# A change to a kernel

A Trainium2 kernel in Tile for eight cores. Each change is traced through the code before it is run; then its result is given, and at the end why.

## The inputs

From the reference program:

~~~python
kernel_name = 'mk_seq_preln_d2_jaxref_r8_e19150'
~~~

The reference program's inputs, by name, type and shape, before any split over the cores:

~~~text
L0_attn_x: bfloat16 [4, 1024, 128]
L0_attn_W_qkv: bfloat16 [384, 128]
L0_attn_W_out: bfloat16 [128, 128]
L0_ffn_w_freq_real: bfloat16 [128, 128]
L0_ffn_w_freq_imag: bfloat16 [128, 128]
L0_ffn_bias: bfloat16 [128]
L1_attn_Wq: bfloat16 [8, 8]
L1_attn_Wk: bfloat16 [8, 8]
L1_attn_Wv: bfloat16 [8, 8]
L1_attn_Wu: bfloat16 [128, 128]
L1_attn_bu: bfloat16 [128]
L1_ffn_wg1: bfloat16 [128, 32]
L1_ffn_bg1: bfloat16 [32]
L1_ffn_wg2: bfloat16 [32, 8]
L1_ffn_w_in: bfloat16 [8, 128, 256]
L1_ffn_w_out: bfloat16 [8, 256, 128]
~~~

## The kernel

This version passes the check below. Parts that the changes do not touch are left out, as marked.

~~~python
import ml_dtypes
import numpy as np
import concourse.bass as bass
from concourse import mybir
from concourse.libnrt import (
    PhysicalAddress,
    get_dma_mask_from_physical,
    logical_to_physical_core_id,
)
BF = mybir.dt.bfloat16
F32 = mybir.dt.float32
ACTF = mybir.ActivationFunctionType
ALU = mybir.AluOpType
AX = mybir.AxisListType
POOL = mybir.EngineType.Pool
EPS = 1e-5
NODE = 128
BIG = 3.3e38
SAFE = 1e30
def input_shard_spec():
    return {}
def _consts():
    p = np.arange(128)
    ident = np.eye(128, dtype=np.float32)
    block = (p[:, None] // 8 == p[None, :] // 8).astype(np.float32)
    head = (p[:, None] // 8 == np.arange(16)[None, :]).astype(np.float32)
    rep = np.zeros((128, 128), np.float32)
    rep[:8] = (np.arange(8)[:, None] == (p[None, :] % 8)).astype(np.float32)
    cb = np.concatenate([ident, block, rep, head], axis=1).astype(ml_dtypes.bfloat16)
    ang = 2 * np.pi * ((p[:, None] * p[None, :]) % 128) / 128.0
    c, s = np.cos(ang), np.sin(ang)
    cf = np.concatenate([c, s, -s], axis=1).astype(np.float32)
    bm = np.where(np.arange(1920)[None, :] - 896 <= p[:, None], 0.0, -BIG)
    mk = np.zeros((2, 128, 64), np.float32)
    q = np.arange(64)
    for h in range(2):
        mk[h, :64] = q[:, None] <= q[None, :]
        mk[h, 64:] = q[:, None] <= q[None, :] - 1 + h
    return cb, cf, (mk * BIG).astype(ml_dtypes.bfloat16), bm.astype(ml_dtypes.bfloat16)
def kernel(tc, ins, outs):
    nc = tc.nc
    out = outs[0]
    cb_np, cf_np, mk_np, bm_np = _consts()
    cb_d = nc.inline_tensor(cb_np, name="own_cb")
    cf_d = nc.inline_tensor(cf_np, name="own_cf")
    mk_d = nc.inline_tensor(mk_np, name="own_mk")
    bm_d = nc.inline_tensor(bm_np, name="own_bm")
    pid = nc.sync.partition_id()
    par = nc.sync.snap(pid % 2)
    bat = nc.sync.snap(pid // 2)
    with (
        tc.sbuf_pool(name="keep", bufs=1) as kp,
        tc.sbuf_pool(name="work", bufs=3) as wp,
        tc.sbuf_pool(name="probs", bufs=6) as pp,
        tc.psum_pool(name="sps", bufs=3) as sps,
        tc.psum_pool(name="ops", bufs=1) as ops,
    ):
        def keep(shape, dt, name):
            return kp.tile(shape, dt, name=name)
        xv = ins["L0_attn_x"].rearrange("b (m p two) d -> b two p m d", p=128, two=2)
        X = keep([128, 2, 4, 128], BF, "X")
        cb = keep([128, 400], BF, "cb")
        wqkv = keep([128, 3, 128], BF, "wqkv")
        mk = keep([128, 64], BF, "mk")
        def xload(src, m0, m1):
            side = par if src == 0 else 1 - par
            nc.sync.dma_start(
                out=X[:, src, m0:m1, :],
                in_=xv[bass.ds(bat, 1), bass.ds(side, 1), :, m0:m1, :].rearrange("b t p m d -> p (b t m) d"),
            )
        xload(0, 0, 1)
        xload(1, 0, 1)
        nc.scalar.dma_start(out=cb[:], in_=cb_d[:, :])
        nc.scalar.dma_start(out=wqkv[:], in_=ins["L0_attn_W_qkv"].rearrange("(t o) c -> o t c", t=3))
        xload(0, 1, 4)
        xload(1, 1, 4)
        nc.sync.dma_start(out=mk[:], in_=mk_d[bass.ds(par, 1), :, :].rearrange("t p q -> p (t q)"))
        wo2 = keep([128, 2, 128], BF, "wo2")
        nc.scalar.dma_start(out=wo2[:, 0, :], in_=ins["L0_attn_W_out"][:, :])
        nc.scalar.dma_start(out=wo2[:, 1, :], in_=ins["L1_attn_Wu"][:, :])
        cf = keep([128, 3, 128], F32, "cf")
        nc.sync.dma_start(out=cf[:], in_=cf_d[:, :].rearrange("p (t q) -> p t q", t=3))
        wf = keep([128, 2, 128], BF, "wf")
        nc.sync.dma_start(out=wf[:, 0, :], in_=ins["L0_ffn_w_freq_real"][:, :])
        nc.sync.dma_start(out=wf[:, 1, :], in_=ins["L0_ffn_w_freq_imag"][:, :])
        w8 = keep([8, 3, 8], BF, "w8")
        for i, n in enumerate(("Wq", "Wk", "Wv")):
            nc.sync.dma_start(out=w8[:, i, :], in_=ins["L1_attn_" + n][:, :])
        brow = keep([128, 2, 128], BF, "brow")
        for i, n in enumerate(("L0_ffn_bias", "L1_attn_bu")):
            nc.sync.dma_start(out=brow[:, i, :], in_=ins[n][:].partition_broadcast(128))
        wg1 = keep([128, 32], BF, "wg1")
        bg1 = keep([32, 1], BF, "bg1")
        wg2 = keep([32, 8], BF, "wg2")
        nc.sync.dma_start(out=wg1[:], in_=ins["L1_ffn_wg1"][:, :])
        nc.sync.dma_start(out=bg1[:], in_=ins["L1_ffn_bg1"][:].unsqueeze(1))
        nc.sync.dma_start(out=wg2[:], in_=ins["L1_ffn_wg2"][:, :])
        win = keep([128, 8, 256], BF, "win")
        wout = keep([128, 8, 2, 128], BF, "wout")
        nc.sync.dma_start(out=win[:], in_=ins["L1_ffn_w_in"].rearrange("e d h -> d e h"))
        nc.sync.dma_start(out=wout[:], in_=ins["L1_ffn_w_out"].rearrange("e (t h) d -> h e t d", t=2))
        ident = cb[:, 0:128]
        blockm = cb[:, 128:256]
        rep8 = cb[0:8, 256:384]
        headm = cb[:, 384:400]
        G = [keep([128, 4, 2, 130 if m == 0 else 128], BF, f"G{m}") for m in range(4)]
        R = [keep([128, 128], BF, f"R{m}") for m in range(4)]
        accs = keep([128, 8, 16], F32, "accs")
        flag = keep([1, 1], mybir.dt.int32, "flag")
        ones = keep([128, 1], BF, "ones")
        nc.gpsimd.memset(ones[:], 1.0)
        nhalf = keep([128, 2], F32, "nhalf")
        nc.gpsimd.memset(nhalf[:], -0.5)
        VA = [[keep([128, 2, 16, 9], BF, f"VA{l}{m}") for m in range(4)] for l in range(2)]
        PB = [keep([128, 16, 128], BF, f"PB{i}") for i in range(2)]
        for m in range(4):
            nc.gpsimd.memset(VA[0][m][:, :, :, 8:9], 1.0)
        for i in range(2):
            nc.gpsimd.memset(PB[i][:, :, 0:64], 0.0)
        for m in range(4):
            nc.gpsimd.memset(VA[1][m][:, :, :, 8:9], 1.0)
        hm = keep([128, 16, 128], BF, "hm")
        nc.scalar.copy(hm[:], headm.unsqueeze(2).broadcast_to([128, 16, 128]))
        wt = keep([128, 5, 128], BF, "wt")
        Mx = keep([128, 128], BF, "Mx")
        bd = keep([128, 3, 128], BF, "bd")
        KT = [[keep([128, 256], BF, f"KT{l}{m}") for m in range(4)] for l in range(2)]
        QM = [[keep([128, 16, 128], BF, f"QM{l}{m}") for m in range(4)] for l in range(2)]
        XT = [[keep([128, 2, 2, 64], BF, f"XT{l}{m}") for m in range(4)] for l in range(2)]
        XS = [keep([128, 128], BF, f"XS{m}") for m in range(4)]
        XT3 = keep([128, 4, 128], BF, "XT3")
        O = ops.tile([128, 2, 16, 9], F32, name="O")
        X2 = [keep([128, 128], F32, f"x2b{m}") for m in range(4)]
        X3 = [keep([128, 128], F32, f"x3_{m}") for m in range(4)]
        GT = keep([128, 4, 8], F32, "GT")
        slow = [False]
        last_exp = [None]
        AUX = ops.tile([128, 512], F32, name="AUX")
        turn = [0]
        lane = [None]
        def aux(off, width, shape, dt):
            ap = AUX[0 : shape[0], off : off + width]
            if dt == BF:
                ap = ap.bitcast(BF)
            ap = ap[:, 0 : int(np.prod(shape[1:]))]
            return ap if len(shape) == 2 else ap.rearrange("p (a b) -> p a b", b=shape[2])
        def mk1(shape, dt, name):
            return aux(0, 256, shape, dt)
        def ms1(shape, dt, name):
            if lane[0] is None:
                turn[0] ^= 1
            return aux(256 + 128 * (turn[0] if lane[0] is None else lane[0]), 128, shape, dt)
        def ln_stats(xs):
            n = len(xs)
            st = wp.tile([128, n, 6], F32, tag=f"st{n}", name="st")
            ag = wp.tile([128, n, 2], F32, tag=f"ag{n}", bufs=4, name="ag")
            for i, x in enumerate(xs):
                nc.vector.bn_stats(st[:, i, :], x)
            for i in range(n):
                nc.vector.bn_aggr(ag[:, i, :], st[:, i, :])
            ve = wp.tile([128, n], F32, tag=f"ve{n}", name="ve")
            nc.vector.tensor_scalar_add(ve[:], ag[:, :, 1], EPS)
            rs = wp.tile([128, n], F32, tag=f"rs{n}", bufs=4, name="rs")
            nc.gpsimd.tensor_tensor(rs[:], ve[:], nhalf[:, 0:n], ALU.pow)
            return ag, rs
        def ln_apply(xs, outs_, ag, rs):
            for i, (x, o) in enumerate(zip(xs, outs_)):
                nc.vector.tensor_scalar(
                    o, x, ag[:, i, 0:1], rs[:, i : i + 1], op0=ALU.subtract, op1=ALU.mult
                )
        def layernorm(xs, outs_):
            ln_apply(xs, outs_, *ln_stats(xs))
        held = [False]
        def take_mk():
            if held[0]:
                return False
            held[0] = True
            return True
        def give_mk():
            held[0] = False
        def qkv(l, m, first=False):
            xt = XT[l][m]
            wq, wk, wv = [(wt if l == 0 else bd)[:, i, :] for i in range(3)]
            while not take_mk():
                yield
                yield
            kp_ = mk1([128, 256], F32, "kk")
            qp = ms1([128, 128], F32, "qq")
            nc.tensor.matmul(
                qp[:].rearrange("p (a b) -> p a b", a=2), lhsT=wq, rhs=xt[:, :, 0, :], start=True, stop=True
            )
            nc.tensor.matmul(kp_[:], lhsT=wk, rhs=xt[:].rearrange("p a b c -> p (a b c)"), start=True, stop=True)
            yield
            qs = wp.tile([128, 128], BF, tag="qs", name="qs")
            nc.vector.tensor_copy(qs[:], qp[:])
            (nc.scalar.copy if first else nc.vector.tensor_copy)(KT[l][m][:], kp_[:])
            give_mk()
            def mask(a, b):
                nc.vector.tensor_tensor(
                    QM[l][m][:, a:b, :], qs[:].unsqueeze(1).broadcast_to([128, b - a, 128]), hm[:, a:b, :], ALU.mult
                )
            if first:
                mask(0, 8)
            yield
            while not take_mk():
                yield
                yield
            pv = mk1([128, 2, 128], F32, "vv")
            for half in range(2):
                nc.tensor.matmul(
                    pv[:, half, :], lhsT=xt[:, half, :, :].rearrange("p b c -> p (b c)"), rhs=wv, start=True, stop=True
                )
            yield
            if not first:
                mask(0, 8)
            (nc.scalar.copy if first else nc.vector.tensor_copy)(
                VA[l][m][:, :, :, 0:8], pv[:].rearrange("p a (h d) -> p a h d", d=8)
            )
            give_mk()
            if first:
                mask(8, 16)
            yield
            yield
            if not first:
                mask(8, 16)
            yield
        def prep0(m, first=False):
            xn = wp.tile([128, 2, 128], BF, tag="xn0", bufs=4, name="xn0")
            xs = [X[:, s, m, :] for s in range(2)]
            ag, rs = ln_stats(xs)
            yield
            yield
            ln_apply(xs, [xn[:, s, :] for s in range(2)], ag, rs)
            yield
            tp = ms1([128, 2, 128], BF, "tpx")
            for s in range(2):
                nc.tensor.transpose(tp[:, s, :], xn[:, s, :], ident)
            yield
            nc.vector.tensor_copy(
                XT[0][m][:].rearrange("p a s c -> p s a c"), tp[:].rearrange("p s (a c) -> p s a c", a=2)
            )
            yield
            yield from qkv(0, m, first)
        def out_weights():
            yield
            tp = ms1([128, 2, 128], BF, "tpw2")
            for i in range(2):
                nc.tensor.transpose(tp[:, i, :], wo2[:, i, :], ident)
            yield
            nc.vector.tensor_copy(wt[:, 3:5, :], tp[:])
            yield
        def freq_weights():
            wff = keep([128, 2, 128], F32, "wff")
            nc.gpsimd.tensor_copy(wff[:], wf[:])
            yield
            yield
            yield
            while not take_mk():
                yield
                yield
            ab = mk1([128, 2, 128], F32, "ab")
            nc.tensor.matmul(ab[:, 0, :], lhsT=wff[:, 0, :], rhs=cf[:, 0, :], start=True, stop=False)
            nc.tensor.matmul(ab[:, 0, :], lhsT=wff[:, 1, :], rhs=cf[:, 1, :], start=False, stop=True)
            nc.tensor.matmul(ab[:, 1, :], lhsT=wff[:, 1, :], rhs=cf[:, 0, :], start=True, stop=False)
            nc.tensor.matmul(ab[:, 1, :], lhsT=wff[:, 0, :], rhs=cf[:, 2, :], start=False, stop=True)
            yield
            abs_ = keep([128, 2, 128], F32, "abs_")
            nc.vector.tensor_copy(abs_[:], ab[:])
            give_mk()
            yield
            mm = ms1([128, 128], F32, "mm")
            nc.tensor.matmul(mm[:], lhsT=abs_[:, 0, :], rhs=cf[:, 0, :], start=True, stop=False)
            nc.tensor.matmul(mm[:], lhsT=abs_[:, 1, :], rhs=cf[:, 2, :], start=False, stop=True)
            yield
            nc.vector.tensor_scalar_mul(Mx[:], mm[:], 1.0 / 128)
            yield
        def bd_weights():
            t1s = keep([8, 3, 128], BF, "t1s")
            for i0, n in ((0, 1), (1, 1), (2, 1)):
                yield
                t1 = ms1([8, n, 128], F32, "t1")
                for i in range(n):
                    nc.tensor.matmul(t1[:, i, :], lhsT=w8[:, i0 + i, :], rhs=rep8, start=True, stop=True)
                yield
                nc.vector.tensor_copy(t1s[:, i0 : i0 + n, :], t1[:])
            for i0, n in ((0, 1), (1, 1), (2, 1)):
                yield
                t2 = ms1([128, n, 128], F32, "t2")
                for i in range(n):
                    nc.tensor.matmul(t2[:, i, :], lhsT=rep8, rhs=t1s[:, i0 + i, :], start=True, stop=True)
                yield
                nc.vector.tensor_tensor(
                    bd[:, i0 : i0 + n, :], t2[:], blockm.unsqueeze(1).broadcast_to([128, n, 128]), ALU.mult
                )
            yield
        def transposed(src, dst):
            tp = ms1([128, 128], BF, "tp")
            nc.tensor.transpose(tp[:], src, ident)
            nc.vector.tensor_copy(dst, tp[:])
        def attn_out(o, w, res, dst, slot):
            r = wp.tile([128, 16], F32, tag="r", name="r")
            nc.vector.reciprocal(r[:], o[:, :, 8])
            on = wp.tile([128, 128], BF, tag="on", name="on")
            nc.vector.tensor_tensor(
                on[:].rearrange("p (h d) -> p h d", d=8), o[:, :, 0:8],
                r[:].unsqueeze(2).broadcast_to([128, 16, 8]), ALU.mult,
            )
            yield
            tp = ms1([128, 128], BF, "tp")
            nc.tensor.transpose(tp[:], on[:], ident)
            nc.vector.scalar_tensor_tensor(
                accs[:, slot, :], o[:, :, 8], 0.0, r[:], op0=ALU.max, op1=ALU.max
            )
            yield
            ont = wp.tile([128, 128], BF, tag="ont", name="ont")
            nc.vector.tensor_copy(ont[:], tp[:])
            yield
            pr = ms1([128, 128], F32, "pr")
            nc.tensor.matmul(pr[:], lhsT=ont[:], rhs=w, start=True, stop=True)
            yield
            nc.vector.tensor_tensor(dst, pr[:], res, ALU.add)
        def mid(m):
            x1 = wp.tile([128, 128], F32, tag="x1", name="x1")
            yield from attn_out(O[:, m % 2], wt[:, 3, :], X[:, 0, m, :], x1[:], m)
            ag, rs = ln_stats([x1[:]])
            x1b = wp.tile([128, 128], F32, tag="x1b", name="x1b")
            nc.gpsimd.tensor_tensor(x1b[:], x1[:], brow[:, 0, :], ALU.add)
            yield
            yield
            yield
            yield
            xn = wp.tile([128, 128], BF, tag="xn1", name="xn")
            ln_apply([x1[:]], [xn[:]], ag, rs)
            yield
            tp = ms1([128, 128], BF, "tp")
            nc.tensor.transpose(tp[:], xn[:], ident)
            yield
            xt = wp.tile([128, 128], BF, tag="xt1", name="xt")
            nc.vector.tensor_copy(xt[:], tp[:])
            yield
            pr = ms1([128, 128], F32, "pr")
            nc.tensor.matmul(pr[:], lhsT=xt[:], rhs=Mx[:], start=True, stop=True)
            yield
            x2 = wp.tile([128, 128], F32, tag="x2", name="x2")
            nc.vector.tensor_tensor(x2[:], pr[:], x1b[:], ALU.add)
            ag, rs = ln_stats([x2[:]])
            nc.gpsimd.tensor_tensor(X2[m][:], x2[:], brow[:, 1, :], ALU.add)
            yield
            yield
            yield
            yield
            xn2 = wp.tile([128, 128], BF, tag="xn1", name="xn2")
            ln_apply([x2[:]], [xn2[:]], ag, rs)
            yield
            tp = ms1([128, 128], BF, "tp")
            nc.tensor.transpose(tp[:], xn2[:], ident)
            yield
            nc.vector.tensor_copy(XS[m][:], tp[:])
            send(m, lambda r: R[m][:], XS[m][:], lambda r: r ^ 1)
            nc.gpsimd.tensor_copy(XT[1][m][:, :, 0, :], XS[m][:].rearrange("p (a c) -> p a c", a=2))
            for _ in range(6):
                yield
            nc.vector.tensor_copy(XT[1][m][:, :, 1, :], R[m][:].rearrange("p (a c) -> p a c", a=2))
            yield
            yield from qkv(1, m)
        def post(m):
            yield from attn_out(O[:, m % 2], wt[:, 4, :], X2[m][:], X3[m][:], 4 + m)
            ag, rs = ln_stats([X3[m][:]])
            yield
            if m < 3:
                yield
                yield
                yield
            xn = wp.tile([128, 128], BF, tag="xn1", name="xn")
            ln_apply([X3[m][:]], [xn[:]], ag, rs)
            yield
            tp = ms1([128, 128], BF, "tp")
            nc.tensor.transpose(tp[:], xn[:], ident)
            yield
            nc.vector.tensor_copy(XT3[:, m, :], tp[:])
            yield
# ... lines 382 to 388 left out
        NU = len(units)
        sp_of, p_of = {}, {}
        ready = {}
        gens = {}
        def scores(t):
            l, m, j, hg, lastu = units[t]
            g = gens.get((l, m))
            while g is not None and g not in over:
                fill()
                part()
                part()
            mj, half = j // 2, j % 2
            if not lastu:
                sp = sps.tile([128, 8, 128], F32, tag="sps", name="sp")
                for k in range(2):
                    h0 = 8 * hg + 4 * k
                    nc.tensor.matmul(
                        sp[:, 4 * k : 4 * k + 4, :], lhsT=KT[l][mj][:, 128 * half : 128 * half + 128],
                        rhs=QM[l][m][:, h0 : h0 + 4, :], start=True, stop=True,
                    )
            else:
                sp = sps.tile([128, 16, 64], F32, tag="sps", name="spb")
                for k in range(2):
                    nc.tensor.matmul(
                        sp[:, 8 * k : 8 * k + 8, :], lhsT=KT[l][m][:, 128:256],
                        rhs=QM[l][m][:, 8 * k : 8 * k + 8, 64:128], start=True, stop=True,
                    )
            sp_of[t] = sp
        def expo(t):
            l, m, j, hg, lastu = units[t]
            scale = (8.0 if l == 0 else 128.0) ** -0.5
            if lastu:
                p, dst = PB[m % 2], PB[m % 2][:, :, 64:128]
            else:
                p = pp.tile([128, 8, 128], BF, tag="p", name="p")
                dst = p[:]
            last_exp[0] = nc.scalar.activation(dst, sp_of.pop(t)[:], ACTF.Exp, scale=scale)
            p_of[t] = p
        def masks(t):
            l, m, j, hg, lastu = units[t]
            if lastu:
                v = p_of[t][:, :, 64:128]
            elif j == 2 * m:
                v = p_of[t][:, :, 0:64]
            else:
                return
            nc.vector.tensor_tensor(v, v, mk[:].unsqueeze(1).broadcast_to([128, v.shape[1], 64]), ALU.min)
        def values(t):
            l, m, j, hg, lastu = units[t]
            p = p_of.pop(t)
            heads = range(16) if lastu else range(8 * hg, 8 * hg + 8)
            for k, h in enumerate(heads):
                nc.tensor.matmul(
                    O[:, m % 2, h, :], lhsT=p[:, k, :], rhs=VA[l][j // 2][:, j % 2, h, :],
                    start=j == 0 and h == 0, stop=lastu and h == 15, skip_group_check=True,
                )
            if lastu:
                ready[(l, m)] = True
        active = [None, None]
        over = []
        def fill():
            for i in range(2):
                if active[i] is None and queue and queue[0][0]():
                    active[i] = queue.pop(0)[1]
        def part():
            for i in range(2):
                if active[i] is not None:
                    lane[0] = i
                    try:
                        next(active[i])
                    except StopIteration:
                        over.append(active[i])
                        active[i] = None
            lane[0] = None
        def slot(t):
            if t < NU:
                expo(t)
            if t + 2 < NU:
                scores(t + 2)
            if 0 <= t - 1 < NU:
                masks(t - 1)
            fill()
            part()
            if 0 <= t - 2 < NU:
                values(t - 2)
            part()
        yes = lambda: True
        queue = []
        for l in range(1):
            for m in range(1, 4):
                gens[(0, m)] = prep0(m)
        for m in range(4):
            gens[(1, m)] = mid(m)
        after = lambda l, m: (lambda: ready.get((l, m), False))
        queue += [(yes, out_weights()), (yes, gens[(0, 2)]), (yes, freq_weights()), (yes, bd_weights()), (yes, gens[(0, 3)])]
        queue += [(after(0, m), gens[(1, m)]) for m in range(4)]
        posts = [post(m) for m in range(4)]
        queue += [(after(1, m), posts[m]) for m in range(3)]
        engines = {mybir.EngineType.PE, mybir.EngineType.DVE, mybir.EngineType.Activation, mybir.EngineType.Pool}
        SPLIT = 4
        with tc.manual_schedule(engines=engines):
            tp = mk1([128, 3, 128], BF, "tpw")
            for i in range(3):
                nc.tensor.transpose(tp[:, i, :], wqkv[:, i, :], ident)
            g0 = prep0(0, True)
            active[0] = g0
            part()
            nc.vector.tensor_copy(wt[:, 0:3, :], tp[:])
            part()
            active[1] = gens[(0, 1)]
            while g0 not in over:
                part()
                part()
            scores(0)
            scores(1)
            for t in range(SPLIT):
                slot(t)
            for m in range(4):
                nc.gpsimd.memset(R[m][:], 0.0)
                nc.gpsimd.memset(G[m][:], 0.0)
        with tc.collective(
            replica_groups=[list(range(8))],
            shared_outs=[t[:] for t in R + G],
            sems=8,
        ) as cc:
            def send(k, dst, src, to):
                sem = cc.sems[k]
                for arm in tc.SwitchCoreId([POOL], n=2 * NODE):
                    me = arm.logical % 8
                    base = arm.logical - me
                    phys = lambda r: logical_to_physical_core_id(base + r, arm.node_id_4, trn_type="TRN2")
                    target = to(me)
                    if target is not None:
                        pa = PhysicalAddress.from_phys(phys(target))
                        mask = get_dma_mask_from_physical(phys(me), phys(target))
                        cc.remote_dma(
                            dst(me), src, remote_sem=sem, pid=pa.pnc, routing_id=pa.rid, dma_engine_mask=mask
                        )
                    got = [r for r in range(8) if to(r) == me]
# ... lines 528 to 530 left out
            with tc.manual_schedule(engines=engines):
                for t in range(SPLIT, NU + 2):
                    slot(t)
                while any(active) or queue:
                    fill()
                    part()
                    part()
            def own_flag():
                bad = wp.tile([128, 128], F32, tag="bad", name="bad")
                nc.vector.tensor_scalar(
                    bad[:], accs[:].rearrange("p a b -> p (a b)"), SAFE, 1.0, op0=ALU.is_le, op1=ALU.subtract
                )
                fl = wp.tile([128, 1], F32, tag="fl", name="fl")
                nc.vector.tensor_reduce(fl[:], bad[:], AX.X, ALU.add)
                nc.vector.tensor_copy(G[0][:, 0, 0, 128:130], fl[:].broadcast_to([128, 2]))
            def all_flag():
                fs = wp.tile([128, 1], F32, tag="fl", name="fs")
                nc.vector.tensor_reduce(fs[:], G[0][:, :, :, 128].rearrange("p a b -> p (a b)"), AX.X, ALU.add)
                fb = wp.tile([128, 1], BF, tag="fb", name="fb")
                nc.vector.tensor_copy(fb[:], fs[:])
                pf = ms1([1, 1], F32, "pf")
                nc.tensor.matmul(pf[:], lhsT=fb[:], rhs=ones[:], start=True, stop=True)
                nc.vector.tensor_scalar(flag[:], pf[:], -0.5, None, op0=ALU.is_lt)
            def after_exp(inst):
                if slow[0]:
                    return
                tc.add_manual_dep(
                    inst.ins, last_exp[0].ins.name,
                    mybir.DependencyInfo(mybir.DependencyClass.NoSync, mybir.DependencyReason.DATA),
                    reason="tables",
                )
            def gates(m0, n, xt3):
                pg = mk1([32, 128 * n], F32, "pg") if n <= 2 else sps.tile([32, 128 * n], F32, tag="sps", name="pg")
                nc.tensor.matmul(pg[:], lhsT=wg1[:], rhs=xt3, start=True, stop=True)
                g1 = wp.tile([32, 128 * n], BF, tag=f"g1{n}", name="g1")
                after_exp(nc.scalar.activation(g1[:], pg[:], ACTF.Gelu, bias=bg1[:]))
                pl = ms1([128, n, 8], F32, "pl")
                for i in range(n):
                    nc.tensor.matmul(pl[:, i, :], lhsT=g1[:, 128 * i : 128 * i + 128], rhs=wg2[:], start=True, stop=True)
                def small(name):
                    return wp.tile([128, n, 8], F32, tag=f"{name}{n}", name=name)
                lg, mx, z, th, den, ex, gm = [small(v) for v in ("lg", "mx", "z", "th", "den", "ex", "gm")]
                sm = wp.tile([128, n], F32, tag=f"sm{n}", name="sm")
                nc.vector.tensor_copy(lg[:], pl[:])
                for i in range(n):
                    nc.vector.max(mx[:, i, :], lg[:, i, :])
                nc.vector.tensor_tensor(z[:], lg[:], mx[:, :, 0:1].broadcast_to([128, n, 8]), ALU.subtract)
                after_exp(nc.scalar.activation(th[:], z[:], ACTF.Tanh, scale=0.5))
                nc.vector.tensor_tensor(gm[:], lg[:], mx[:, :, 1:2].broadcast_to([128, n, 8]), ALU.is_ge)
                nc.vector.tensor_scalar(den[:], th[:], -1.0, 1.0, op0=ALU.mult, op1=ALU.add)
                nc.vector.reciprocal(den[:], den[:])
                nc.vector.scalar_tensor_tensor(ex[:], th[:], 1.0, den[:], op0=ALU.add, op1=ALU.mult)
                nc.vector.tensor_reduce(sm[:], ex[:], AX.X, ALU.add)
                nc.vector.reciprocal(sm[:], sm[:])
                nc.vector.tensor_tensor(gm[:], gm[:], ex[:], ALU.mult)
                nc.vector.tensor_tensor(
                    GT[:, m0 : m0 + n, :], gm[:], sm[:].unsqueeze(2).broadcast_to([128, n, 8]), ALU.mult
                )
            def moe(m, xt3, x3, last):
                po = None
                for eg in range(2):
                    hp = sps.tile([128, 8, 128], F32, tag="sps", name="hp")
# ... lines 593 to 595 left out
                    hh = pp.tile([128, 8, 128], BF, tag="p", name="hh")
                    after_exp(nc.scalar.activation(hh[:], hp[:], ACTF.Gelu))
                    if po is None:
                        po = sps.tile([128, 8, 128], F32, tag="sps", name="po")
# ... lines 600 to 605 left out
                    w = wp.tile([128, 4, 128], BF, tag="wy", bufs=4, name="wy")
# ... lines 607 to 629 left out
            def recompute():
                slow[0] = True
                BM = keep([128, 1920], BF, "BM")
                XI = keep([128, 8, 128], BF, "XI")
                XB = keep([128, 8, 128], F32, "XB")
                QS = keep([128, 8, 128], BF, "QS")
                KS = keep([128, 8, 128], BF, "KS")
                VS = keep([128, 8, 128], BF, "VS")
                S = keep([128, 1024], F32, "S")
                P = keep([128, 8, 128], BF, "P")
                PT = keep([128, 8, 128], BF, "PT")
                ON = keep([128, 128], BF, "ON")
                nc.sync.dma_start(out=BM[:], in_=bm_d[:, :])
                with tc.For_i(0, 4, 1) as b:
# ... lines 644 to 648 left out
                    for l in range(2):
                        wq, wk, wv = [(wt if l == 0 else bd)[:, i, :] for i in range(3)]
                        scale = (8.0 if l == 0 else 128.0) ** -0.5
                        with tc.For_i(0, 8, 1) as c:
                            at = (slice(None), bass.ds(c, 1), slice(None))
                            xn = wp.tile([128, 128], BF, tag="xn1", name="sxn")
                            layernorm([XB[at].rearrange("p a d -> p (a d)")], [xn[:]])
                            xt = wp.tile([128, 128], BF, tag="xt1", name="sxt")
                            transposed(xn[:], xt[:])
                            kq = sps.tile([128, 3, 128], F32, tag="sps", name="skq")
# ... lines 659 to 663 left out
                        with tc.For_i(0, 8, 1) as c:
                            at = (slice(None), bass.ds(c, 1), slice(None))
                            with tc.For_i(0, 16, 1) as h:
                                qm = wp.tile([128, 128], BF, tag="sqm", name="sqm")
# ... lines 668 to 671 left out
                                sp = sps.tile([128, 1024], F32, tag="sps", name="ssp")
# ... lines 673 to 678 left out
                                mx = wp.tile([128, 1], F32, tag="smx", name="smx")
                                nc.vector.tensor_reduce(mx[:], S[:], AX.X, ALU.max)
                                nc.vector.tensor_scalar_mul(mx[:], mx[:], -scale)
                                den = wp.tile([128, 1], F32, tag="sden", name="sden")
# ... lines 683 to 685 left out
                                tp = sps.tile([128, 8, 128], BF, tag="sps", name="stp")
# ... lines 687 to 697 left out
                            ont = wp.tile([128, 128], BF, tag="ont", name="sont")
# ... lines 699 to 701 left out
                            x = wp.tile([128, 128], F32, tag="x2", name="sx")
# ... lines 703 to 705 left out
                            xn = wp.tile([128, 128], BF, tag="xn1", name="sxn")
                            layernorm([x[:]], [xn[:]])
                            xt = wp.tile([128, 128], BF, tag="xt1", name="sxt")
# ... lines 709 to 714 left out
                            else:
                                gates(0, 1, xt[:])
                                y = wp.tile([128, 128], BF, tag="sy", name="sy")
# ... lines 718 to 739 left out
~~~

## The check

Each version is built for the chip and then run in the instruction-level simulator with its race detector on. The run must end, and the outputs must be finite and agree with the reference within bounds. A version can fail by a data race, a semaphore race, a deadlock, NaN or inf, wrong values, a read of memory that it has not written, or a refusal by the build. The simulator fills memory that was never written with NaN and refuses most reads of bytes that still belong to an earlier tile. Tile gives a tile its slot at its first write; tiles of one tag take their slots in the order in which the code first writes them, while other ready work may be reordered; a deadlock over slots is found when the kernel is built.

## Change 1, to the kernel above

~~~diff
--- before.py
+++ after.py
@@ -29,7 +29,9 @@
     cb = np.concatenate([ident, block, rep, head], axis=1).astype(ml_dtypes.bfloat16)
     ang = 2 * np.pi * ((p[:, None] * p[None, :]) % 128) / 128.0
     c, s = np.cos(ang), np.sin(ang)
-    cf = np.concatenate([c, s, -s], axis=1).astype(np.float32)
+    hi = lambda v: v.astype(ml_dtypes.bfloat16)
+    lo = lambda v: (v - hi(v).astype(np.float64)).astype(ml_dtypes.bfloat16)
+    cf = np.concatenate([f(v) for v in (c, s, -s) for f in (hi, lo)], axis=1)
     bm = np.where(np.arange(1920)[None, :] - 896 <= p[:, None], 0.0, -BIG)
     mk = np.zeros((2, 128, 64), np.float32)
     q = np.arange(64)
@@ -78,8 +80,8 @@
         wo2 = keep([128, 2, 128], BF, "wo2")
         nc.scalar.dma_start(out=wo2[:, 0, :], in_=ins["L0_attn_W_out"][:, :])
         nc.scalar.dma_start(out=wo2[:, 1, :], in_=ins["L1_attn_Wu"][:, :])
-        cf = keep([128, 3, 128], F32, "cf")
-        nc.sync.dma_start(out=cf[:], in_=cf_d[:, :].rearrange("p (t q) -> p t q", t=3))
+        cf = keep([128, 6, 128], BF, "cf")
+        nc.sync.dma_start(out=cf[:], in_=cf_d[:, :].rearrange("p (t q) -> p t q", t=6))
         wf = keep([128, 2, 128], BF, "wf")
         nc.sync.dma_start(out=wf[:, 0, :], in_=ins["L0_ffn_w_freq_real"][:, :])
         nc.sync.dma_start(out=wf[:, 1, :], in_=ins["L0_ffn_w_freq_imag"][:, :])
@@ -111,6 +113,9 @@
         nc.gpsimd.memset(ones[:], 1.0)
         nhalf = keep([128, 2], F32, "nhalf")
         nc.gpsimd.memset(nhalf[:], -0.5)
+        for m in range(4):
+            nc.vector.memset(R[m][:], 0.0)
+            nc.vector.memset(G[m][:], 0.0)
         VA = [[keep([128, 2, 16, 9], BF, f"VA{l}{m}") for m in range(4)] for l in range(2)]
         PB = [keep([128, 16, 128], BF, f"PB{i}") for i in range(2)]
         for m in range(4):
@@ -138,18 +143,17 @@
         AUX = ops.tile([128, 512], F32, name="AUX")
         turn = [0]
         lane = [None]
-        def aux(off, width, shape, dt):
-            ap = AUX[0 : shape[0], off : off + width]
+        def view(ap, shape, dt):
+            ap = ap[0 : shape[0], :]
             if dt == BF:
                 ap = ap.bitcast(BF)
             ap = ap[:, 0 : int(np.prod(shape[1:]))]
             return ap if len(shape) == 2 else ap.rearrange("p (a b) -> p a b", b=shape[2])
-        def mk1(shape, dt, name):
-            return aux(0, 256, shape, dt)
         def ms1(shape, dt, name):
             if lane[0] is None:
                 turn[0] ^= 1
-            return aux(256 + 128 * (turn[0] if lane[0] is None else lane[0]), 128, shape, dt)
+            k = turn[0] if lane[0] is None else lane[0]
+            return view(AUX[:, 256 * k : 256 * k + 256], shape, dt)
         def ln_stats(xs):
             n = len(xs)
             st = wp.tile([128, n, 6], F32, tag=f"st{n}", name="st")
@@ -170,77 +174,76 @@
                 )
         def layernorm(xs, outs_):
             ln_apply(xs, outs_, *ln_stats(xs))
-        held = [False]
-        def take_mk():
-            if held[0]:
-                return False
-            held[0] = True
-            return True
-        def give_mk():
-            held[0] = False
-        def qkv(l, m, first=False):
+        def qk_mm(l, m, qk):
             xt = XT[l][m]
-            wq, wk, wv = [(wt if l == 0 else bd)[:, i, :] for i in range(3)]
-            while not take_mk():
-                yield
-                yield
-            kp_ = mk1([128, 256], F32, "kk")
-            qp = ms1([128, 128], F32, "qq")
+            wq, wk = [(wt if l == 0 else bd)[:, i, :] for i in range(2)]
             nc.tensor.matmul(
-                qp[:].rearrange("p (a b) -> p a b", a=2), lhsT=wq, rhs=xt[:, :, 0, :], start=True, stop=True
+                qk[:, 256:384].rearrange("p (a b) -> p a b", a=2), lhsT=wq, rhs=xt[:, :, 0, :], start=True, stop=True
             )
-            nc.tensor.matmul(kp_[:], lhsT=wk, rhs=xt[:].rearrange("p a b c -> p (a b c)"), start=True, stop=True)
-            yield
-            qs = wp.tile([128, 128], BF, tag="qs", name="qs")
-            nc.vector.tensor_copy(qs[:], qp[:])
-            (nc.scalar.copy if first else nc.vector.tensor_copy)(KT[l][m][:], kp_[:])
-            give_mk()
-            def mask(a, b):
-                nc.vector.tensor_tensor(
-                    QM[l][m][:, a:b, :], qs[:].unsqueeze(1).broadcast_to([128, b - a, 128]), hm[:, a:b, :], ALU.mult
-                )
-            if first:
-                mask(0, 8)
-            yield
-            while not take_mk():
-                yield
-                yield
-            pv = mk1([128, 2, 128], F32, "vv")
+            nc.tensor.matmul(
+                qk[:, 0:256], lhsT=wk, rhs=xt[:].rearrange("p a b c -> p (a b c)"), start=True, stop=True
+            )
+        def v_mm(l, m, pv):
+            xt = XT[l][m]
+            wv = (wt if l == 0 else bd)[:, 2, :]
             for half in range(2):
                 nc.tensor.matmul(
                     pv[:, half, :], lhsT=xt[:, half, :, :].rearrange("p b c -> p (b c)"), rhs=wv, start=True, stop=True
                 )
-            yield
-            if not first:
-                mask(0, 8)
-            (nc.scalar.copy if first else nc.vector.tensor_copy)(
-                VA[l][m][:, :, :, 0:8], pv[:].rearrange("p a (h d) -> p a h d", d=8)
+        def q_copy(qk):
+            qs = wp.tile([128, 128], BF, tag="qs", name="qs")
+            nc.vector.tensor_copy(qs[:], qk[:, 256:384])
+            return qs
+        def q_mask(l, m, qs, a, b):
+            nc.vector.tensor_tensor(
+                QM[l][m][:, a:b, :], qs[:].unsqueeze(1).broadcast_to([128, b - a, 128]), hm[:, a:b, :], ALU.mult
             )
-            give_mk()
-            if first:
-                mask(8, 16)
-            yield
-            yield
-            if not first:
-                mask(8, 16)
-            yield
-        def prep0(m, first=False):
+        def v_copy(copy, l, m, pv):
+            copy(VA[l][m][:, :, :, 0:8], pv.rearrange("p a (h d) -> p a h d", d=8))
+        def qkv(l, m, qk=None):
+            if qk is None:
+                qk = ms1([128, 384], BF, "qk")
+                qk_mm(l, m, qk)
+            yield
+            qs = q_copy(qk)
+            nc.vector.tensor_copy(KT[l][m][:], qk[:, 0:256])
+            q_mask(l, m, qs, 0, 8)
+            yield
+            pv = ms1([128, 2, 128], F32, "vv")
+            v_mm(l, m, pv)
+            yield
+            v_copy(nc.vector.tensor_copy, l, m, pv)
+            q_mask(l, m, qs, 8, 16)
+            yield
+        def x_norm(m, ag, rs):
             xn = wp.tile([128, 2, 128], BF, tag="xn0", bufs=4, name="xn0")
-            xs = [X[:, s, m, :] for s in range(2)]
-            ag, rs = ln_stats(xs)
-            yield
-            yield
-            ln_apply(xs, [xn[:, s, :] for s in range(2)], ag, rs)
-            yield
-            tp = ms1([128, 2, 128], BF, "tpx")
+            ln_apply([X[:, s, m, :] for s in range(2)], [xn[:, s, :] for s in range(2)], ag, rs)
+            return xn
+        def x_transpose(tp, xn):
             for s in range(2):
                 nc.tensor.transpose(tp[:, s, :], xn[:, s, :], ident)
-            yield
+        def x_copy(m, tp):
             nc.vector.tensor_copy(
-                XT[0][m][:].rearrange("p a s c -> p s a c"), tp[:].rearrange("p s (a c) -> p s a c", a=2)
+                XT[0][m][:].rearrange("p a s c -> p s a c"), tp.rearrange("p s (a c) -> p s a c", a=2)
             )
-            yield
-            yield from qkv(0, m, first)
+        def x_stats(m):
+            return ln_stats([X[:, s, m, :] for s in range(2)])
+        def prep0(m):
+            ag, rs = x_stats(m)
+            yield
+            yield
+            yield
+            yield
+            xn = x_norm(m, ag, rs)
+            yield
+            tp = ms1([128, 2, 128], BF, "tpx")
+            x_transpose(tp, xn)
+            yield
+            x_copy(m, tp)
+            yield
+            yield from qkv(0, m)
+        def rest1(qk):
+            yield from qkv(0, 1, qk)
         def out_weights():
             yield
             tp = ms1([128, 2, 128], BF, "tpw2")
@@ -250,48 +253,46 @@
             nc.vector.tensor_copy(wt[:, 3:5, :], tp[:])
             yield
         def freq_weights():
-            wff = keep([128, 2, 128], F32, "wff")
-            nc.gpsimd.tensor_copy(wff[:], wf[:])
-            yield
-            yield
-            yield
-            while not take_mk():
-                yield
-                yield
-            ab = mk1([128, 2, 128], F32, "ab")
-            nc.tensor.matmul(ab[:, 0, :], lhsT=wff[:, 0, :], rhs=cf[:, 0, :], start=True, stop=False)
-            nc.tensor.matmul(ab[:, 0, :], lhsT=wff[:, 1, :], rhs=cf[:, 1, :], start=False, stop=True)
-            nc.tensor.matmul(ab[:, 1, :], lhsT=wff[:, 1, :], rhs=cf[:, 0, :], start=True, stop=False)
-            nc.tensor.matmul(ab[:, 1, :], lhsT=wff[:, 0, :], rhs=cf[:, 2, :], start=False, stop=True)
-            yield
-            abs_ = keep([128, 2, 128], F32, "abs_")
-            nc.vector.tensor_copy(abs_[:], ab[:])
-            give_mk()
+            yield
+            ab = ms1([128, 2, 128], F32, "ab")
+            for i, terms in enumerate((((0, 0), (1, 1)), ((1, 0), (0, 2)))):
+                n = 0
+                for w_, c_ in terms:
+                    for part_ in range(2):
+                        nc.tensor.matmul(
+                            ab[:, i, :], lhsT=wf[:, w_, :], rhs=cf[:, 2 * c_ + part_, :], start=n == 0, stop=n == 3
+                        )
+                        n += 1
+            yield
+            abs_ = keep([128, 2, 2, 128], BF, "abs_")
+            nc.vector.tensor_copy(abs_[:, 0], ab)
+            nc.vector.tensor_tensor(abs_[:, 1], ab, abs_[:, 0], ALU.subtract)
             yield
             mm = ms1([128, 128], F32, "mm")
-            nc.tensor.matmul(mm[:], lhsT=abs_[:, 0, :], rhs=cf[:, 0, :], start=True, stop=False)
-            nc.tensor.matmul(mm[:], lhsT=abs_[:, 1, :], rhs=cf[:, 2, :], start=False, stop=True)
-            yield
-            nc.vector.tensor_scalar_mul(Mx[:], mm[:], 1.0 / 128)
+            n = 0
+            for i, c_ in ((0, 0), (1, 2)):
+                for pa, pc in ((0, 0), (0, 1), (1, 0)):
+                    nc.tensor.matmul(
+                        mm, lhsT=abs_[:, pa, i, :], rhs=cf[:, 2 * c_ + pc, :], start=n == 0, stop=n == 5
+                    )
+                    n += 1
+            yield
+            nc.vector.tensor_scalar_mul(Mx[:], mm, 1.0 / 128)
             yield
         def bd_weights():
             t1s = keep([8, 3, 128], BF, "t1s")
-            for i0, n in ((0, 1), (1, 1), (2, 1)):
-                yield
-                t1 = ms1([8, n, 128], F32, "t1")
-                for i in range(n):
-                    nc.tensor.matmul(t1[:, i, :], lhsT=w8[:, i0 + i, :], rhs=rep8, start=True, stop=True)
-                yield
-                nc.vector.tensor_copy(t1s[:, i0 : i0 + n, :], t1[:])
-            for i0, n in ((0, 1), (1, 1), (2, 1)):
-                yield
-                t2 = ms1([128, n, 128], F32, "t2")
-                for i in range(n):
-                    nc.tensor.matmul(t2[:, i, :], lhsT=rep8, rhs=t1s[:, i0 + i, :], start=True, stop=True)
-                yield
-                nc.vector.tensor_tensor(
-                    bd[:, i0 : i0 + n, :], t2[:], blockm.unsqueeze(1).broadcast_to([128, n, 128]), ALU.mult
-                )
+            yield
+            t1 = ms1([8, 3, 128], BF, "t1")
+            for i in range(3):
+                nc.tensor.matmul(t1[:, i, :], lhsT=w8[:, i, :], rhs=rep8, start=True, stop=True)
+            yield
+            nc.vector.tensor_copy(t1s[:], t1)
+            yield
+            t2 = ms1([128, 3, 128], BF, "t2")
+            for i in range(3):
+                nc.tensor.matmul(t2[:, i, :], lhsT=rep8, rhs=t1s[:, i, :], start=True, stop=True)
+            yield
+            nc.vector.tensor_tensor(bd[:], t2, blockm.unsqueeze(1).broadcast_to([128, 3, 128]), ALU.mult)
             yield
         def transposed(src, dst):
             tp = ms1([128, 128], BF, "tp")
@@ -336,7 +337,7 @@
             nc.tensor.transpose(tp[:], xn[:], ident)
             yield
             xt = wp.tile([128, 128], BF, tag="xt1", name="xt")
-            nc.vector.tensor_copy(xt[:], tp[:])
+            nc.vector.tensor_copy(xt[:], tp)
             yield
             pr = ms1([128, 128], F32, "pr")
             nc.tensor.matmul(pr[:], lhsT=xt[:], rhs=Mx[:], start=True, stop=True)
@@ -474,38 +475,51 @@
             part()
         yes = lambda: True
         queue = []
-        for l in range(1):
-            for m in range(1, 4):
-                gens[(0, m)] = prep0(m)
+        for m in range(2, 4):
+            gens[(0, m)] = prep0(m)
         for m in range(4):
             gens[(1, m)] = mid(m)
         after = lambda l, m: (lambda: ready.get((l, m), False))
-        queue += [(yes, out_weights()), (yes, gens[(0, 2)]), (yes, freq_weights()), (yes, bd_weights()), (yes, gens[(0, 3)])]
+        queue += [(yes, gens[(0, 2)]), (yes, out_weights()), (yes, freq_weights()), (yes, gens[(0, 3)]), (yes, bd_weights())]
         queue += [(after(0, m), gens[(1, m)]) for m in range(4)]
         posts = [post(m) for m in range(4)]
         queue += [(after(1, m), posts[m]) for m in range(3)]
         engines = {mybir.EngineType.PE, mybir.EngineType.DVE, mybir.EngineType.Activation, mybir.EngineType.Pool}
         SPLIT = 4
         with tc.manual_schedule(engines=engines):
-            tp = mk1([128, 3, 128], BF, "tpw")
+            T = [sps.tile([128, 2, 512], F32, tag="sps", name=f"T{i}") for i in range(3)]
+            tpw = view(T[0][:, 0, :], [128, 3, 128], BF)
             for i in range(3):
-                nc.tensor.transpose(tp[:, i, :], wqkv[:, i, :], ident)
-            g0 = prep0(0, True)
-            active[0] = g0
-            part()
-            nc.vector.tensor_copy(wt[:, 0:3, :], tp[:])
-            part()
+                nc.tensor.transpose(tpw[:, i, :], wqkv[:, i, :], ident)
+            s0 = x_stats(0)
+            nc.vector.tensor_copy(wt[:, 0:3, :], tpw)
+            xn0 = x_norm(0, *s0)
+            tp0 = view(T[0][:, 1, :], [128, 2, 128], BF)
+            x_transpose(tp0, xn0)
+            s1 = x_stats(1)
+            x_copy(0, tp0)
+            qk0 = T[1][:, 0, :]
+            qk_mm(0, 0, qk0)
+            nc.scalar.copy(KT[0][0][:], qk0[:, 0:256])
+            xn1 = x_norm(1, *s1)
+            qs0 = q_copy(qk0)
+            q_mask(0, 0, qs0, 0, 8)
+            v0 = T[1][:, 1, 0:256].rearrange("p (a b) -> p a b", a=2)
+            v_mm(0, 0, v0)
+            v_copy(nc.scalar.copy, 0, 0, v0)
+            tp1 = view(T[2][:, 0, :], [128, 2, 128], BF)
+            x_transpose(tp1, xn1)
+            q_mask(0, 0, qs0, 8, 16)
+            x_copy(1, tp1)
+            scores(0)
+            qk1 = T[2][:, 1, :]
+            qk_mm(0, 1, qk1)
+            gens[(0, 1)] = rest1(qk1)
+            next(gens[(0, 1)])
             active[1] = gens[(0, 1)]
-            while g0 not in over:
-                part()
-                part()
-            scores(0)
             scores(1)
             for t in range(SPLIT):
                 slot(t)
-            for m in range(4):
-                nc.gpsimd.memset(R[m][:], 0.0)
-                nc.gpsimd.memset(G[m][:], 0.0)
         with tc.collective(
             replica_groups=[list(range(8))],
             shared_outs=[t[:] for t in R + G],
@@ -560,7 +574,7 @@
                     reason="tables",
                 )
             def gates(m0, n, xt3):
-                pg = mk1([32, 128 * n], F32, "pg") if n <= 2 else sps.tile([32, 128 * n], F32, tag="sps", name="pg")
+                pg = ms1([32, 128 * n], F32, "pg") if n <= 2 else sps.tile([32, 128 * n], F32, tag="sps", name="pg")
                 nc.tensor.matmul(pg[:], lhsT=wg1[:], rhs=xt3, start=True, stop=True)
                 g1 = wp.tile([32, 128 * n], BF, tag=f"g1{n}", name="g1")
                 after_exp(nc.scalar.activation(g1[:], pg[:], ACTF.Gelu, bias=bg1[:]))
~~~

### Trace

1. Hunks in order.
- `_consts`: `cf` becomes six bf16 hi/lo blocks, [128, 768]; the SBUF tile `cf` becomes [128, 6, 128] BF.
- The R and G memsets move from Pool, after the slots, to `nc.vector.memset`, before the schedule.
- `mk1`, `take_mk` and `give_mk` go; `ms1` gives each of two lanes 256 fp32 columns (1024 B) of the AUX bank.
- `qkv` and `prep0` are split into helpers; `qk = ms1([128, 384], BF, "qk")`.
- `freq_weights` uses bf16 hi/lo products in lanes; `wff` goes.
- `bd_weights` uses `ms1([8, 3, 128], BF, "t1")` and `ms1([128, 3, 128], BF, "t2")`.
- `mid`: `tp` without `[:]`.
- The queue order changes; the start-up code is straight-line over three `sps` tiles `T`.
- `gates`: `pg` from `ms1`.

2. `cf`: three arrays times (hi, lo) give 6 x 128 = 768 columns, in the order c_hi, c_lo, s_hi, s_lo, -s_hi, -s_lo. `cf[:, 2 * c_ + part_, :]` with c_ = 0, 1, 2 picks them correctly. The byte size per partition is 1536 in both versions. `lo` is the remainder after bf16, so the pair keeps about 16 bits. Is the product of the second stage accurate enough? hi*hi, hi*lo and lo*hi are kept; only lo*lo is dropped. `Mx` is bf16 anyway. Values close.

3. Accumulation groups in `freq_weights`: for i = 0, n runs 0..3, start at 0 and stop at 3; i = 1 the same. The Trainium skill's PSUM page says a first matmul clears bits over the whole bank per quadrant. Could another lane's start in AUX fall inside a group? Each group is issued in one section with no `yield`, and the schedule is manual, so PE order is unbroken. The data of finished groups stays. The six terms of `mm` are likewise unbroken. Closed.

4. R and G memsets: written on DVE ahead of the collective; `shared_outs` names these tiles, and the first remote write is in `mid`, inside the collective. Who else writes R or G earlier? `own_flag` and send come later. `mid` starts only when `ready[(0, m)]` is set by `values`. If the first query tile has three units, as its two 64-key-half structure suggests (the units lines are left out), its last is t = 2 and `values(2)` runs in `slot(4)`, after SPLIT. So `send` exists by then. Closed as far as printed.

5. Lanes: lane k is columns 256k..256k+255, two lanes = 512 columns = 2 KiB, one bank. `qk` BF 384 = 768 B, `pv` 256 fp32 = 1024 B, `ab` 1024 B, `t1` 768 B: all fit. Does a value outlive a reuse? In `qkv`, `qk` is read by `q_copy` and the KT copy before `pv` is taken; the masks use `qs` in SBUF. A generator keeps its lane until StopIteration. In `gates`, `pg` and `pl` take alternate turns, and [32, 256] fits. Closed.

6. `T` tiles: [128, 2, 512] fp32 is 4096 B, two banks; `sp` is the same size. Three slots give 6 banks, plus O (288 fp32 = 1152 B, padded to one) and AUX: 8. Fits.
`scores(0)` needs a slot: T[0] is last read by `x_copy(0, tp0)`, issued before. `scores(1)` needs T[1], last read by the V copy and `q_copy`, issued before.
In `slot(0)`, `scores(2)` may need T[2], while its last readers `q_copy(qk1)` and the KT copy are issued by `part()` afterwards. Is this a cycle? PE would wait at `scores(2)`; DVE's next items are `x_stats(2)` and `q_copy`, which need only `qk_mm(0, 1, qk1)`, issued on PE before `scores(1)`. No DVE item ahead of them needs `scores(2)`. No cycle; PE waits briefly.

7. `rest1`: `next(gens[(0, 1)])` runs with `qk` given, so it reaches the first `yield` without using a lane. The first units with m = 1 spin in `scores` until it is in `over`; `active[1]` advances it and `over.append` records the same object. `gens.get((0, 0))` is None, and KT[0][0], QM[0][0] and VA[0][0] are all written by the straight-line code before `scores(0)`. `xn0` has 4 bufs for 4 uses; `ag2` and `rs2` have 4. Closed.

8. Weights against readers: `bd_weights` is popped before any `mid`, and has about 5 sections; `mid` reaches `qkv(1, m)` after more than 25. `out_weights` is popped second; `freq_weights` third. `wt[:, 3:5]` and `Mx` are written in program order before use. Closed.

9. Are the new operands legal? In `qk_mm` the call from `qkv` with `qk = ms1([128, 384], BF, "qk")` makes `nc.tensor.matmul(qk[:, 256:384]..., start=True, stop=True)` and `qk[:, 0:256]` write a bf16 PSUM operand. The same holds for `t1` and `t2`. These are ordinary matmuls, not transposes. Before, `kk`, `qq`, `t1` and `t2` were all F32; every BF PSUM view was a transpose output.
The Trainium skill's PSUM page gives TensorE's output as fp32 on trn2, except transposes, which write the input dtype; bf16 output of a non-transpose matmul is given only for the later chip. So these outputs are outside the hardware rule.

10. Would this be harmless if accepted? `qs`, `KT`, `t1s` and `bd` are bf16, and no group accumulates over several matmuls (each has start and stop), so one rounding in PSUM gives the same numbers. Values would survive; the question is the rule alone. The start-up uses fp32 views (`T[1][:, 0, :]`, `T[2][:, 1, :]`), so the first offending instruction is `prep0(2)`'s `qkv` or `bd_weights`' `t1`; all are traced on every build.

11. Remaining places: one PSUM input in `nc.vector.tensor_tensor(abs_[:, 1], ab, abs_[:, 0], ALU.subtract)`, legal. DVE and ACT reading T[1] bank 0 are two engines on one bank within a tile, which Tile orders. The left-out lines (units, send, moe, parts of recompute) are not judged.

12. Weighing: memory, slots, lanes and arithmetic all close. What stays open is the bf16 output of plain matmuls in `qk`, `t1` and `t2`, contrary to the stated trn2 rule and met on every build. Whether the builder enforces it is not printed, so the forecast is a refusal by the build, with a fair chance of a pass if it is tolerated.

Verdict before the run: the build refuses it (chance of passing: 42 in 100).

### Result

The version was refused by the build.

~~~text
AssertionError: matmul output must be fp32 out.dtype=bfloat16
~~~

## Trying a fix

Step 9 found it: `out.dtype=bfloat16` is the BF view of `qk`, `t1` or `t2`, each a plain matmul's output. All three need fp32, but 384 fp32 columns exceed a lane's 256, so Q and K take turns and `bd_weights` works in blocks of two and one.

~~~diff
--- before.py
+++ after.py
@@ -175,13 +175,17 @@
         def layernorm(xs, outs_):
             ln_apply(xs, outs_, *ln_stats(xs))
+        def q_mm(l, m, q):
+            wq = (wt if l == 0 else bd)[:, 0, :]
+            nc.tensor.matmul(
+                q.rearrange("p (a b) -> p a b", a=2), lhsT=wq, rhs=XT[l][m][:, :, 0, :], start=True, stop=True
+            )
+        def k_mm(l, m, k):
+            wk = (wt if l == 0 else bd)[:, 1, :]
+            nc.tensor.matmul(
+                k, lhsT=wk, rhs=XT[l][m][:].rearrange("p a b c -> p (a b c)"), start=True, stop=True
+            )
         def qk_mm(l, m, qk):
-            xt = XT[l][m]
-            wq, wk = [(wt if l == 0 else bd)[:, i, :] for i in range(2)]
-            nc.tensor.matmul(
-                qk[:, 256:384].rearrange("p (a b) -> p a b", a=2), lhsT=wq, rhs=xt[:, :, 0, :], start=True, stop=True
-            )
-            nc.tensor.matmul(
-                qk[:, 0:256], lhsT=wk, rhs=xt[:].rearrange("p a b c -> p (a b c)"), start=True, stop=True
-            )
+            q_mm(l, m, qk[:, 256:384])
+            k_mm(l, m, qk[:, 0:256])
         def v_mm(l, m, pv):
             xt = XT[l][m]
@@ -191,7 +195,7 @@
                     pv[:, half, :], lhsT=xt[:, half, :, :].rearrange("p b c -> p (b c)"), rhs=wv, start=True, stop=True
                 )
-        def q_copy(qk):
+        def q_copy(q):
             qs = wp.tile([128, 128], BF, tag="qs", name="qs")
-            nc.vector.tensor_copy(qs[:], qk[:, 256:384])
+            nc.vector.tensor_copy(qs[:], q)
             return qs
         def q_mask(l, m, qs, a, b):
@@ -203,9 +207,16 @@
         def qkv(l, m, qk=None):
             if qk is None:
-                qk = ms1([128, 384], BF, "qk")
-                qk_mm(l, m, qk)
-            yield
-            qs = q_copy(qk)
-            nc.vector.tensor_copy(KT[l][m][:], qk[:, 0:256])
+                q = ms1([128, 128], F32, "qq")
+                q_mm(l, m, q)
+                yield
+                qs = q_copy(q)
+                k = ms1([128, 256], F32, "kk")
+                k_mm(l, m, k)
+                yield
+            else:
+                k = qk[:, 0:256]
+                yield
+                qs = q_copy(qk[:, 256:384])
+            nc.vector.tensor_copy(KT[l][m][:], k)
             q_mask(l, m, qs, 0, 8)
             yield
@@ -282,16 +293,20 @@
         def bd_weights():
             t1s = keep([8, 3, 128], BF, "t1s")
-            yield
-            t1 = ms1([8, 3, 128], BF, "t1")
-            for i in range(3):
-                nc.tensor.matmul(t1[:, i, :], lhsT=w8[:, i, :], rhs=rep8, start=True, stop=True)
-            yield
-            nc.vector.tensor_copy(t1s[:], t1)
-            yield
-            t2 = ms1([128, 3, 128], BF, "t2")
-            for i in range(3):
-                nc.tensor.matmul(t2[:, i, :], lhsT=rep8, rhs=t1s[:, i, :], start=True, stop=True)
-            yield
-            nc.vector.tensor_tensor(bd[:], t2, blockm.unsqueeze(1).broadcast_to([128, 3, 128]), ALU.mult)
+            for i0, n in ((0, 2), (2, 1)):
+                yield
+                t1 = ms1([8, n, 128], F32, "t1")
+                for i in range(n):
+                    nc.tensor.matmul(t1[:, i, :], lhsT=w8[:, i0 + i, :], rhs=rep8, start=True, stop=True)
+                yield
+                nc.vector.tensor_copy(t1s[:, i0 : i0 + n, :], t1)
+            for i0, n in ((0, 2), (2, 1)):
+                yield
+                t2 = ms1([128, n, 128], F32, "t2")
+                for i in range(n):
+                    nc.tensor.matmul(t2[:, i, :], lhsT=rep8, rhs=t1s[:, i0 + i, :], start=True, stop=True)
+                yield
+                nc.vector.tensor_tensor(
+                    bd[:, i0 : i0 + n, :], t2, blockm.unsqueeze(1).broadcast_to([128, n, 128]), ALU.mult
+                )
             yield
         def transposed(src, dst):
@@ -503,5 +518,5 @@
             nc.scalar.copy(KT[0][0][:], qk0[:, 0:256])
             xn1 = x_norm(1, *s1)
-            qs0 = q_copy(qk0)
+            qs0 = q_copy(qk0[:, 256:384])
             q_mask(0, 0, qs0, 0, 8)
             v0 = T[1][:, 1, 0:256].rearrange("p (a b) -> p a b", a=2)
~~~

Every printed plain matmul now writes fp32 and each lane view holds at most 256 columns. K overwrites Q's columns only after `q_copy`. `qkv` gains one section and `bd_weights` four, still well ahead of the `bd` readers. What the refusal may have hidden is the slot of `T[2]`: `scores(2)` may need it before the code issues the last readers of `qk1`. No cycle appears between the engines, so a pass is likelier than not. Chance of passing: 77 in 100.

The patched version passed the check.

The run confirms the cause and that the start-up code builds without a deadlock; the patched version was not run on a chip. For the check the patch cures the fault, since the products are fp32. It gives up the 384-column packing: the K matmul now waits for `q_copy`, and `t1` and `t2` take two passes each. No run tested the `qkv` and `bd_weights` hunks separately.

## Why change 1 failed

The deciding rule is the builder's: a plain matmul's output is fp32. The Trainium skill's PSUM page states the same for trn2 and excepts transposes, so the BF views for `tpx`, `tpw2` and `tp` may stay. Before the change these lines were protected by F32 for `kk`, `qq`, `t1` and `t2`, with a 256-column area under `take_mk` for K and V and one block at a time in `bd_weights`.

On a chip. The build refuses this version, so no program exists and nothing reaches a chip.

The trace in hindsight. The forecast was right, and by the real cause: step 9 decided it.

Step 8 is false in "after more than 25": `mid` has exactly 25 yields before `qkv(1, m)`, 4 of them in `attn_out`. Its conclusion stands, also with the nine sections that `bd_weights` has in the patched version.

Step 12's doubt, "Whether the builder enforces it is not printed", is settled: it does. Step 6's "No cycle" was hidden by the refusal and is borne out by the patched version, which keeps the order of `scores(2)` and the readers of `qk1`. Step 4 rested on the left-out unit list ("three units") and on the partly left-out `send`; the patched version passed with both as they were. Step 10's claim that values would survive a bf16 rounding in PSUM was not run, since the patched version writes fp32 there.

To carry over. When PSUM views are repacked to fit a smaller area, check the dtype of every matmul output separately from that of the transposes: on trn2 a plain matmul writes fp32 only, so a bf16 view that fits a transpose cannot hold a product.
